# A change to a kernel

A Trainium2 kernel in raw Bass for eight cores. Each change is traced through the code before it is run; then its result is given, and at the end why.

## The inputs

From the reference program:

~~~python
kernel_name = 'mk_seq_postln_d1_jaxref_2048_b321e4'
~~~

The reference program's inputs, by name, type and shape, before any split over the cores:

~~~text
L0_attn_hidden_states: float32 [8, 2048, 2048]
L0_attn_q_a_w: float32 [1536, 2048]
L0_attn_q_a_ln_w: float32 [1536]
L0_attn_q_b_w: float32 [3072, 1536]
L0_attn_kv_a_w: float32 [576, 2048]
L0_attn_kv_a_ln_w: float32 [512]
L0_attn_kv_b_w: float32 [4096, 512]
L0_attn_o_w: float32 [2048, 2048]
L0_ffn_gate_w: float32 [5632, 2048]
L0_ffn_up_w: float32 [5632, 2048]
L0_ffn_down_w: float32 [2048, 5632]
L0_ffn_gate_s: float32 [5632]
L0_ffn_up_s: float32 [5632]
L0_ffn_down_s: float32 [2048]
~~~

## The kernel

This version passes the check below. Parts that the changes do not touch are left out, as marked.

~~~python
import numpy as np
from contextlib import ExitStack
import concourse.bass as bass
import concourse.mybir as mybir
from concourse.bass_utils import run_bass_kernel_spmd
F32 = mybir.dt.float32
BF16 = mybir.dt.bfloat16
AX = mybir.AxisListType.X
AF = mybir.ActivationFunctionType
ALU = mybir.AluOpType
D = 2048
H = 16
NOPE, ROPE, VD = 128, 64, 128
QHD = NOPE + ROPE
QL = 1536
LAT = 512
KVA = LAT + ROPE
INTER = 5632
EPS_RMS = 1e-6
EPS_LN = 1e-5
DC = D // 128
QLC = QL // 128
LATC = LAT // 128
IC = INTER // 128
HALF = IC // 2
NEG = -1.0e30
def after(eng, sem, count):
    if count > 0:
        eng.wait_ge(sem, count)
def open_sems(nc, es, names):
    return [es.enter_context(nc.semaphore(n)) for n in names.split()]
def latent(nc, io, T, S):
    NP = S // 512
    NX = 7
    NR = 3
    with ExitStack() as es:
        def sb(name, shape, dt=BF16):
            return es.enter_context(nc.sbuf_tensor(name, list(shape), dt))
        OX, Qp, c_fm, kpe_lo, cI, cMask = T["OX"], T["Qp"], T["c_fm"], T["kpe_lo"], T["cI"], T["cMask"]
        rqa = sb("rqa_fm", [128, QLC * S])
        qln, kln = T["qln_c"], T["kln_c"]
        qa_w = [OX[:, j * D:(j + 1) * D] for j in range(QLC)]
        kv_w = [OX[:, (QLC + j) * D:(QLC + j + 1) * D] for j in range(LATC)]
# ... lines 44 to 62 stand in the diff
        t1, t2 = sq, [accC, accQ]
        raw = [kraw[:].bitcast(BF16)[:, i * 512:(i + 1) * 512] for i in range(2)]
        w_in = open_sems(nc, es, " ".join(f"l_w{j}" for j in range(LATC + 1 + QLC)))
        x_in = open_sems(nc, es, " ".join(f"l_x{j}" for j in range(NX)))
        qb_in = open_sems(nc, es, " ".join(f"l_qb{j}" for j in range(NR)))
        (consts, casts, kc_in, init, xquad, c_mm, k_mm, q_mm, sumc_mm, rot_mm, sumq_mm, sqc, accc, sqq, accq, rqa_ok,
         msc, rootc, rc_ok, c_out, kraw_ok, kr1, kr2, kpe_ok, msq, rootq, rbc_ok, prod, q_out, raw_ok, qrot, r1, r2,
         r3) = open_sems(
            nc, es, "l_consts l_casts l_kc_in l_init l_xquad l_c_mm l_k_mm l_q_mm l_sumc_mm l_rot_mm l_sumq_mm l_sqc"
# ... lines 72 to 77 left out
        with nc.Block(no_gpsimd_drain=True) as blk:
            @blk.gpsimd
            def _(gp):
                def load_x(n):
                    m = n - NX
                    if m >= 0:
                        if m % 4 == 3:
                            gp.wait_ge(q_mm, QLC * (m // 4 + 1))
                        else:
                            gp.wait_ge(xquad, 3 * (m // 4) + m % 4 + 1)
                    gp.dma_start(out=xq[n % NX], in_=io["xq"][n]).then_inc(x_in[n % NX], 16)
                gp.dma_start(out=kv_w[0], in_=io["kva_t"][0]).then_inc(w_in[0], 16)
                for n in range(4):
                    load_x(n)
                for j in range(1, LATC):
                    gp.dma_start(out=kv_w[j], in_=io["kva_t"][j]).then_inc(w_in[j], 16)
                gp.dma_start(out=pe_w, in_=io["kpe_t"]).then_inc(w_in[LATC], 16)
                for j in range(QLC):
                    gp.dma_start(out=qa_w[j], in_=io["qa_t"][j]).then_inc(w_in[LATC + 1 + j], 16)
                for n in range(4, 7):
                    load_x(n)
                gp.dma_start(out=cI[:], in_=io["ident"]).then_inc(casts, 16)
                gp.dma_start(out=cMask[:], in_=io["mask"]).then_inc(casts, 16)
                gp.dma_start(out=cRotT[:], in_=io["rotT"]).then_inc(casts, 16)
                gp.dma_start(out=cosf[:], in_=io["cos_fm2"]).then_inc(casts, 16)
                gp.dma_start(out=sinf[:], in_=io["sin_fm2"]).then_inc(casts, 16)
                for n in range(7, 4 * NP):
                    load_x(n)
                for n, ch in enumerate(chunks):
                    after(gp, prod, NP * (n - NR + 1))
                    gp.dma_start(out=qbw[n % NR][:], in_=io["qb_t"][ch]).then_inc(qb_in[n % NR], 16)
            @blk.sync
            def _(sp):
                sp.dma_start(out=qln[:], in_=io["qaln_cols"]).then_inc(consts, 16)
                sp.dma_start(out=kln[:], in_=io["kvln_cols"]).then_inc(consts, 16)
                sp.dma_start(out=rot32[:], in_=io["rotT"]).then_inc(consts, 16)
                for t in range(NP):
                    after(sp, kpe_ok, t)
                    sp.dma_start(out=kcos[:], in_=io["cos_fm2"][0:64, t * 512:(t + 1) * 512]).then_inc(kc_in, 16)
                    sp.dma_start(out=ksin[:], in_=io["sin_fm2"][0:64, t * 512:(t + 1) * 512]).then_inc(kc_in, 16)
            @blk.tensor
            def _(pe):
                def group(t, ps, w, width, done, last=False):
                    for d in range(DC):
# ... lines 122 to 124 left out
                        mm = pe.matmul(ps, w[:, d * width:(d + 1) * width], xq[n % NX][:, (d % 4) * 512:(d % 4 + 1) * 512],
# ... lines 126 to 184 left out
            def _(act):
                act.wait_ge(consts, 48)
                for t in range(NP):
# ... lines 188 to 202 left out
                    for j in range(QLC):
# ... lines 204 to 218 left out
                        act.activation(rqa[:, j * S + t * 512:j * S + (t + 1) * 512], pQ[m % 2][:], AF.Copy,
                                       scale=qln[:, j:j + 1]).then_inc(rqa_ok, 1)
# ... lines 221 to 230 left out
            def _(dve):
# ... lines 232 to 278 left out
                def finish_rope(m):
                    _, ch, piece = items[m]
# ... lines 281 to 290 left out
                for m, (n, ch, piece) in enumerate(items):
                    tok = slice(piece * 512, (piece + 1) * 512)
                    if m == 0:
                        norm_q(NP - 1)
                        dve.wait_ge(rbc_ok, NP)
                    dve.wait_ge(prod, m + 1)
                    if ch < 16:
                        dve.tensor_mul(OX[:, ch * S + piece * 512:ch * S + (piece + 1) * 512], pC[m % 4][:],
                                       rbc[:, tok]).then_inc(q_out, 1)
                    else:
                        dve.wait_ge(raw_ok, pe_count(m) + 1)
                        dve.tensor_mul(t1[pe_count(m) % 2][:], pC[m % 4][:], cosf[:, tok]).then_inc(q_out, 1)
# ... lines 303 to 307 left out
def attention(nc, io, T, S):
    TC, NP = S // 128, S // 512
    NE, ND = 4, 4
    ROWS = H * TC
    with ExitStack() as es:
        def sb(name, shape, dt=BF16):
# ... lines 314 to 323 stand in the diff
        stat = sb("astat", [128, 4 * 8], F32)
        pD = [ps(f"pD{i}", [128, 1024]) for i in range(3)]
        pM = [ps(f"pM{i}", [128, 512]) for i in range(2)]
        cI, cMask, c_fm, OX, Qp = T["cI"], T["cMask"], T["c_fm"], T["OX"], T["Qp"]
        kpe = [T["kpe_lo"], sb("kpe_hi", [128, S])]
        kw_in = open_sems(nc, es, "a_kw0 a_kw1")
        vw_in = open_sems(nc, es, "a_vw0 a_vw1")
        (score, mx, negmax, expd, summed, rsum, diag, turned, t_act, t_dve, kprod, k_out, vprod, v_out, pv, o_out,
         khi_in, khi_zero) = open_sems(
            nc, es, "a_score a_mx a_negmax a_expd a_summed a_rsum a_diag a_turned a_t_act a_t_dve a_kprod a_k_out"
# ... lines 334 to 339 left out
        def seg0(r):
            return (r // TC) * segs[TC] + segs[r % TC]
# ... lines 342 to 373 left out
        with nc.Block(no_gpsimd_drain=True) as blk:
            @blk.gpsimd
            def _(gp):
                def diagonal(r):
                    gp.wait_ge(rsum, r + 1)
                    if r >= ND:
                        gp.wait_ge(turned, gr0(r - ND + 1))
                    c0 = 8 * (r % 4)
                    gp.tensor_scalar_mul(Dg[r % ND][:], cI[:], stat[:, c0 + 5:c0 + 6]).then_inc(diag, 1)
                def load_weights(h):
                    after(gp, kprod, NP * (h - 1))
                    gp.dma_start(out=kw[h % 2][:], in_=io["kvbk_l"][h]).then_inc(kw_in[h % 2], 16)
                    if h % 2 == 0:
                        after(gp, vprod, 8 * (h // 2 - 1))
                        gp.dma_start(out=vw[(h // 2) % 2][:], in_=io["kvbv_p"][h // 2]).then_inc(vw_in[(h // 2) % 2], 16)
# ... lines 389 to 399 stand in the diff
                def take_bank(b):
                    if freed[b] is not None:
                        pe.wait_ge(*freed[b])
                    return b
                def keys(h, j):
                    b = take_bank(bank_of["k", h, j])
                    pe.wait_ge(kw_in[h % 2], 16 * (h // 2 + 1))
                    for l in range(LATC):
                        mm = pe.matmul(pM[b][:], kw[h % 2][:, l * 128:(l + 1) * 128],
                                       c_fm[:, l * S + j * 512:l * S + (j + 1) * 512],
                                       start=(l == 0), stop=(l == LATC - 1))
                    mm.then_inc(kprod, 1)
                    freed[b] = (k_out, h * NP + j + 1)
                def values(p, j):
                    b = take_bank(bank_of["v", p, j])
                    pe.wait_ge(vw_in[p % 2], 16 * (p // 2 + 1))
                    for t in (2 * j, 2 * j + 1):
                        for l in range(LATC):
                            mm = pe.matmul(pM[b][:, (t % 2) * 256:(t % 2 + 1) * 256],
# ... lines 419 to 423 left out
                def scores(r, g):
# ... lines 425 to 432 left out
                    for c in range(g * 1024, g * 1024 + width(qc, g), 512):
# ... lines 434 to 441 left out
                        mm = pe.matmul(bank, Qp[:, pch * S + qc * 128:pch * S + (qc + 1) * 128],
                                       kpe[h // 8][:, c:c + n], start=False, stop=True)
                    mm.then_inc(score, 1)
                def transposes(s, g):
                    r = s - 3
                    if not 0 <= r < ROWS or g >= ngr[r % TC]:
                        return
                    qc = r % TC
                    b = take_bank(bank_of[r, g])
                    pe.wait_ge(diag, r + 1)
                    for kt in range(4 * g, min(4 * g + 4, qc + 1)):
                        mm = pe.matmul(pM[b][:, (kt % 4) * 128:(kt % 4 + 1) * 128], E[r % NE][:, kt * 128:(kt + 1) * 128],
                                       Dg[r % ND][:], start=True, stop=True)
                    mm.then_inc(turned, 1)
                    freed[b] = (t_dve, dve0(r) + g // 2 + 1) if g % 2 else (t_act, act0(r) + g // 2 + 1)
                def apply(s, half):
# ... lines 458 to 467 left out
                    for kt in range(half * 2 * (qb + 1), (half + 1) * 2 * (qb + 1)):
                        q0 = max(0, kt - 4 * qb) * 128
                        v0 = kt * 256 + (h % 2) * 128
                        mm = pe.matmul(pM[0][:, q0:512], vt[(h // 2) % 2][:, v0:v0 + 128],
# ... lines 472 to 491 left out
            def _(act):
                def copy_turned(s, g):
                    r = s - 3
                    if not 0 <= r < ROWS or g >= ngr[r % TC]:
                        return
                    qc, n = r % TC, r // 4
                    k = min(4, qc + 1 - 4 * g)
                    act.wait_ge(turned, gr0(r) + g + 1)
                    after(act, pv, n - 1)
                    dst = PT[n % 2][:].rearrange("p (k q) -> p k q", q=512)
                    act.copy(dst[:, 4 * g:4 * g + k, (qc % 4) * 128:(qc % 4 + 1) * 128],
                             pM[bank_of[r, g]][:, 0:k * 128].rearrange("p (k q) -> p k q", q=128)).then_inc(t_act, 1)
                def exponentials(r, g):
                    if not 0 <= r < ROWS or g >= nseg[r % TC]:
                        return
                    qc, c0 = r % TC, 8 * (r % 4)
# ... lines 508 to 512 left out
                    act.activation(E[r % NE][:, g * 1024:g * 1024 + n], pD[i % 3][:, 0:n], AF.Exp,
                                   bias=stat[:, c0 + 2:c0 + 3],
                                   accum_out=stat[:, c0 + 3 + g:c0 + 4 + g]).then_inc(expd, 1)
# ... lines 516 to 529 left out
            def _(dve):
# ... lines 531 to 533 left out
                def copy_turned(s, g):
                    r = s - 3
                    if not 0 <= r < ROWS or g >= ngr[r % TC]:
                        return
                    qc, n = r % TC, r // 4
                    k = min(4, qc + 1 - 4 * g)
                    dve.wait_ge(turned, gr0(r) + g + 1)
                    after(dve, pv, n - 1)
                    dst = PT[n % 2][:].rearrange("p (k q) -> p k q", q=512)
                    dve.tensor_copy(dst[:, 4 * g:4 * g + k, (qc % 4) * 128:(qc % 4 + 1) * 128],
                                    pM[bank_of[r, g]][:, 0:k * 128].rearrange("p (k q) -> p k q", q=128)).then_inc(t_dve, 1)
                def row_max(r, g):
                    if r >= ROWS or g >= nseg[r % TC]:
                        return
                    qc, c0 = r % TC, 8 * (r % 4)
# ... lines 549 to 557 left out
                def inverse_sum(r):
                    if not 0 <= r < ROWS:
                        return
                    qc, c0 = r % TC, 8 * (r % 4)
                    dve.wait_ge(expd, seg0(r) + nseg[qc])
                    tot = stat[:, c0 + 3:c0 + 4]
                    if nseg[qc] == 2:
                        dve.tensor_add(tot, tot, stat[:, c0 + 4:c0 + 5]).then_inc(summed, 1)
                        dve.wait_ge(summed, longs(r) + 1)
                    after(dve, diag, r - 3)
                    dve.reciprocal(stat[:, c0 + 5:c0 + 6], tot).then_inc(rsum, 1)
                dve.memset(kpe[1][0:64, :], 0.0).then_inc(khi_zero, 1)
                for j in range(NP):
                    key_piece(0, j)
                for s in range(SLOTS):
                    row_max(s, 0)
                    inverse_sum(s - 2)
                    copy_turned(s, 1)
                    row_max(s, 1)
# ... lines 577 to 710 stand in the diff
    HT = GT // 2
    DP = D // 512
    QT = IC // 4
    R = 6
    PG = 2 * IC + DP * QT
    QE = QT - 5
# ... lines 717 to 723 stand in the diff
        sil = [sb(f"sil{i}", [128, HT], F32) for i in range(2)]
        gates = sb("gates_sb", [128, IC], F32)
        ups = sb("ups_sb", [128, IC], F32)
        bst = sb("bst", [128, TB * DP * 6], F32)
# ... lines 728 to 733 stand in the diff
        x1_rows, x2_rows = T["x1_rows"], T["x2_rows"]
        slots = open_sems(nc, es, " ".join(f"f_w{i}" for i in range(R)))
        rows_in = open_sems(nc, es, "f_row0 f_row1 f_row2 f_row3")
        spill = open_sems(nc, es, "f_spill0 f_spill1")
        (scales, gate_mm, up_mm, down_q, down_mm, silu, hdn, evict, added, stat, x1_in, mean_var, var_ok, root, rstd_ok,
# ... lines 739 to 744 stand in the diff
                return OXf[:, s * 1024:s * 1024 + 512]
            return OXf[:, tc * D + dp * 512:tc * D + (dp + 1) * 512]
        def row0(i):
            return OXf[:, i * 4096:(i + 1) * 4096].rearrange("p (a b) -> p a b", a=4)[:, :, 0:512]
# ... lines 749 to 754 stand in the diff
                        grp, i = m // PG, m % PG
                        if i < 2 * IC:
                            gp.wait_ge(gate_mm if i % 2 == 0 else up_mm, 2 * (grp * IC + i // 2) + 2)
                        else:
                            dp, q = (i - 2 * IC) // QT, (i - 2 * IC) % QT
                            if q == QT - 1:
                                gp.wait_ge(down_mm, TB * (grp * DP + dp + 1))
                            else:
                                gp.wait_ge(down_q, (grp * DP + dp) * (QT - 1) + q + 1)
                    i = n % PG
                    if i < 2 * IC:
                        src = io["gate_l"][i // 2] if i % 2 == 0 else io["up_l"][i // 2]
                    else:
                        src = io["down_q"][i - 2 * IC]
                    gp.dma_start(out=ring[n % R][:], in_=src).then_inc(slots[n % R], 16)
            @blk.sync
# ... lines 771 to 777 stand in the diff
                        sp.dma_start(
                            out=x1p[:].rearrange("p (t c) -> p t c", t=TB),
                            in_=x1_rows[grp * GT:(grp + 1) * GT, dp * 512:(dp + 1) * 512].rearrange(
                                "(t p) c -> p t c", p=128)).then_inc(x1_in, 16)
                        if grp == 0:
                            for tc in range(TB):
                                sp.wait_ge(stat, TB * dp + tc + 1)
                                sp.dma_start(out=x2_rows[tc * 128:(tc + 1) * 128, dp * 512:(dp + 1) * 512],
                                             in_=piece(0, dp, tc)).then_inc(spill[dp % 2], 16)
                    if grp == 0:
                        sp.wait_ge(spill[0], 16 * TB * DP // 2)
                        sp.wait_ge(spill[1], 16 * TB * DP // 2)
# ... lines 790 to 794 left out
                        for tc in range(TB):
                            sp.wait_ge(row_ok, tc + 1)
                            sp.dma_start(out=out_hbm[tc * 128:(tc + 1) * 128, :].rearrange("p (a b) -> p a b", a=4),
                                         in_=row0(tc % 4)).then_inc(stored, 16)
                            if tc + 4 < TB:
                                sp.wait_ge(stored, 16 * (tc + 1))
                                load_row(tc + 4)
                for tc in range(TB):
                    sp.wait_ge(row_ok, TB + tc + 1)
                    sp.dma_start(out=out_hbm[GT + tc * 128:GT + (tc + 1) * 128, 0:D // 2],
                                 in_=OXf[:, tc * D:tc * D + D // 2]).then_inc(stored, 16)
                sp.wait_ge(stored, 16 * 2 * TB)
            @blk.tensor
# ... lines 808 to 813 stand in the diff
                        for j, (freed, done) in enumerate(((silu, gate_mm), (hdn, up_mm))):
                            n = grp * PG + 2 * ii + j
                            take_tile(n)
                            for half in range(2):
                                b = b0 + 2 * j + half
                                if ii >= 2:
                                    pe.wait_ge(freed, 2 * (k - 2) + half + 1)
                                elif grp > 0:
                                    pe.wait_ge(evict, TB * (grp * DP - 1) + b + 1)
                                c0 = grp * GT + half * HT
                                for d in range(DC):
                                    mm = pe.matmul(P[b][:], ring[n % R][:, d * 128:(d + 1) * 128],
# ... lines 826 to 831 stand in the diff
                            n = grp * PG + 2 * IC + dp * QT + q
                            take_tile(n)
                            for hf in range(2):
                                for i4 in range(4):
                                    ii = 4 * q + i4
                                    for tc in range(4 * hf, 4 * hf + 4):
                                        if ii == 0 and dp > 0:
                                            pe.wait_ge(evict, TB * (grp * DP + dp - 1) + tc + 1)
                                        elif ii == 0 and tc % 4 == 0:
                                            pe.wait_ge(hdn, 2 * (grp * IC + IC - 1 + hf))
                                        mm = pe.matmul(P[tc][:], h_fm[:, ii * GT + tc * 128:ii * GT + (tc + 1) * 128],
                                                       ring[n % R][:, i4 * 512:(i4 + 1) * 512],
                                                       start=(ii == 0), stop=(ii == IC - 1))
                                        if ii == IC - 1:
                                            mm.then_inc(down_mm, 1)
                            if q < QT - 1:
                                mm.then_inc(down_q, 1)
                for tc in range(TB):
                    for q in range(QE, QT):
                        n = NG * PG - QT + q
                        if tc == 0:
                            take_tile(n)
                        for i4 in range(4):
                            ii = 4 * q + i4
                            mm = pe.matmul(P[tc][:], h_fm[:, ii * GT + tc * 128:ii * GT + (tc + 1) * 128],
                                           ring[n % R][:, i4 * 512:(i4 + 1) * 512], start=False, stop=(ii == IC - 1))
# ... lines 858 to 868 stand in the diff
                                           scale=gates[:, ii:ii + 1]).then_inc(silu, 1)
                    if grp == 0:
                        act.wait_ge(var_ok, 1)
                        act.activation(rstd[:], rstd[:], AF.Sqrt).then_inc(root, 1)
                for tc in range(TB):
                    col = rstd[:, tc:tc + 1]
                    act.wait_ge(var_ok, tc + 2)
                    act.activation(col, col, AF.Sqrt).then_inc(root, 1)
                    row = OXf[:, tc * D + D // 2:(tc + 1) * D]
                    act.wait_ge(nmr_ok, tc + 2)
                    act.activation(row, row, AF.Identity, bias=nmr[:, tc:tc + 1], scale=col).then_inc(row_act, 1)
                    act.wait_ge(row_act, tc + 1)
                    act.dma_start(out=out_hbm[GT + tc * 128:GT + (tc + 1) * 128, D // 2:D],
                                  in_=row).then_inc(stored_act, 16)
# ... lines 883 to 891 stand in the diff
                            dve.wait_ge(silu, m + 1)
                            dve.scalar_tensor_tensor(
                                h_fm[:, ii * GT + half * HT:ii * GT + (half + 1) * HT], P[4 * (ii % 2) + 2 + half][:],
                                ups[:, ii:ii + 1], sil[half][:], op0=ALU.mult, op1=ALU.mult).then_inc(hdn, 1)
                        if grp > 0 and ii % 4 == 3 and ii // 4 < TB:
                            tc = ii // 4
                            dve.wait_ge(rows_in[tc % 4], 16 * (tc // 4 + 1))
                            dve.tensor_scalar(row0(tc % 4), row0(tc % 4), mv[:, 2 * tc:2 * tc + 1],
                                              rstd[:, tc:tc + 1], op0=ALU.subtract, op1=ALU.mult).then_inc(row_ok, 1)
                    if grp > 0:
                        dve.wait_ge(stored, 16 * TB)
                    for dp in range(DP - grp):
# ... lines 904 to 906 left out
                        for tc in range(TB):
                            dve.wait_ge(down_mm, e + tc + 1)
                            dve.tensor_tensor(piece(grp, dp, tc), P[tc][:], dsb[:, dp * 512:(dp + 1) * 512],
                                              ALU.mult).then_inc(evict, 1)
# ... lines 911 to 919 left out
                    if grp == 0:
# ... lines 921 to 925 left out
                        var = mv[:].rearrange("p (t c) -> p t c", c=2)[:, :, 1]
# ... lines 927 to 930 left out
                        mean = mv[:].rearrange("p (t c) -> p t c", c=2)[:, :, 0]
# ... lines 932 to 956 left out
def build_program(S=2048):
# ... lines 958 to 968 left out
    io = {k: nc.dram_tensor(k, s, F32, kind="ExternalInput").ap() for k, s in shapes.items()}
    out_hbm = nc.dram_tensor("out", [S, D], F32, kind="ExternalOutput").ap()
    with ExitStack() as es:
        def sb(stack, name, shape, dt=BF16, **kw):
            return stack.enter_context(nc.sbuf_tensor(name, list(shape), dt, **kw))
        T = {"x1_rows": nc.dram_tensor("x1_rows", [S, D], BF16).ap(),
             "x2_rows": nc.dram_tensor("x2_rows", [S // 2, D], F32).ap()}
        T["cI"] = sb(es, "cI", [128, 128])
        T["cMask"] = sb(es, "cMask", [128, 128])
        T["stats"] = sb(es, "stats", [128, 22], F32)
# ... lines 979 to 994 stand in the diff
    qb = inputs["L0_attn_q_b_w"]
    kvb = inputs["L0_attn_kv_b_w"]
    gate_w = inputs["L0_ffn_gate_w"]
    up_w = inputs["L0_ffn_up_w"]
    down_w = inputs["L0_ffn_down_w"]
    o_w = inputs["L0_attn_o_w"]
    d = {}
    d["qa_t"] = ac(inputs["L0_attn_q_a_w"].reshape(QLC, 128, DC, 128).transpose(0, 3, 2, 1).reshape(QLC, 128, D))
# ... lines 1003 to 1050 left out
def kernel(**inputs):
    x = np.asarray(inputs["L0_attn_hidden_states"])
    B, S, _ = x.shape
# ... lines 1054 to 1065 left out
~~~

## The check

Each version is built for the chip and then run in the instruction-level simulator with its race detector on. The run must end, and the outputs must be finite and agree with the reference within bounds. A version can fail by a data race, a semaphore race, a deadlock, NaN or inf, wrong values, a read of memory that it has not written, or a refusal by the build. The simulator fills memory that was never written with NaN and refuses most reads of bytes that still belong to an earlier tile.

## Change 1, to the kernel above

~~~diff
--- before.py
+++ after.py
@@ -44,19 +44,22 @@
         pe_w = Qp[:, 0:DC * ROPE]
         x0 = DC * ROPE
         xq = [Qp[:, x0 + i * 2048:x0 + (i + 1) * 2048] for i in range(NX)]
-        qbw = [sb(f"qbw{i}", [128, QL]) for i in range(NR)]
-        cosf = sb("cosf", [128, S])
-        sinf = sb("sinf", [128, S])
+        free = T["spare"]
+        qbw = [free[:, i * QL:(i + 1) * QL] for i in range(NR)]
+        f0 = NR * QL
+        cosf = free[:, f0:f0 + S]
+        sinf = free[:, f0 + S:f0 + 2 * S]
         cRotT = sb("cRotT", [128, 128])
         rot32 = sb("rot32", [128, 128], F32)
         ones = sb("ones32", [128, 128], F32)
-        rbc = sb("rbc", [128, S], F32)
-        kcos = sb("kcos", [64, 512], F32)
+        rbc = free[:, f0 + 2 * S:f0 + 4 * S].bitcast(F32)
+        f1 = f0 + 4 * S
+        kcos = Qp[0:64, 7 * S + 1024:8 * S].bitcast(F32)
         ksin = sb("ksin", [64, 512], F32)
-        kraw = sb("kraw", [128, 512], F32)
-        accC = sb("accC", [128, 512], F32)
-        accQ = sb("accQ", [128, 512], F32)
-        sq = [sb(f"sq{i}", [128, 512], F32) for i in range(2)]
+        kraw = free[:, f1:f1 + 1024].bitcast(F32)
+        accC = free[:, f1 + 1024:f1 + 2048].bitcast(F32)
+        accQ = free[:, f1 + 2048:f1 + 3072].bitcast(F32)
+        sq = [free[:, f1 + 3072 + i * 1024:f1 + 4096 + i * 1024].bitcast(F32) for i in range(2)]
         rc = sb("rc", [128, 512], F32)
         P = [es.enter_context(nc.psum_tensor(f"pL{b}", [128, 512], F32)) for b in range(8)]
         pC, pK, pS, pQ = P[0:4], P[4], P[5], P[6:8]
@@ -314,10 +317,12 @@
             return es.enter_context(nc.sbuf_tensor(name, list(shape), dt))
         def ps(name, shape):
             return es.enter_context(nc.psum_tensor(name, list(shape), F32))
-        kfm = [sb(f"kfm{i}", [128, S]) for i in range(2)]
-        vt = [sb(f"vt{i}", [128, TC * 256]) for i in range(2)]
+        free = T["spare"][:, 2 * D:]
+        kfm = [free[:, i * S:(i + 1) * S] for i in range(2)]
+        vt = [free[:, 2 * S + i * TC * 256:2 * S + (i + 1) * TC * 256] for i in range(2)]
         kw = [sb(f"kw{i}", [128, LAT]) for i in range(2)]
-        vw = [sb(f"vw{i}", [128, LATC * 256]) for i in range(2)]
+        f0 = 2 * S + 2 * TC * 256
+        vw = [free[:, f0 + i * LATC * 256:f0 + (i + 1) * LATC * 256] for i in range(2)]
         E = [sb(f"E{i}", [128, S]) for i in range(NE)]
         PT = [sb(f"PT{i}", [128, TC * 512]) for i in range(2)]
         Dg = [sb(f"Dg{i}", [128, 128]) for i in range(ND)]
@@ -389,11 +394,27 @@
                 gp.dma_start(out=kpe[1][64:128, :], in_=kpe[0][0:64, :]).then_inc(khi_in, 16)
                 for h in range(3):
                     load_weights(h)
+                def load_out(hv):
+                    gp.dma_start(out=T["h_fm"][:, hv * D:(hv + 1) * D], in_=io["ow_l"][hv]).then_inc(T["ow_in"], 16)
                 for r in range(ROWS):
                     diagonal(r)
+                    if r == 9 * TC + 4:
+                        gp.wait_ge(khi_in, 16)
+                        gp.wait_ge(score, seg0(9 * TC))
+                        for hv in (13, 14, 4):
+                            load_out(hv)
+                    if r > 9 * TC and r % TC == 8:
+                        h = r // TC - 1
+                        gp.wait_ge(score, seg0((h + 1) * TC))
+                        load_out(5 + h - 8)
+                    if r == TC * (H - 1) + 4:
+                        gp.wait_ge(kprod, H * NP)
+                        gp.wait_ge(vprod, H * 4)
+                        for hv in range(4):
+                            load_out(hv)
                     if r % TC == TC - 1 and r // TC + 3 < H:
                         load_weights(r // TC + 3)
-                gp.wait_ge(khi_in, 16)
+                gp.wait_ge(T["ow_in"], 16 * len(T["ow_early"]))
             @blk.tensor
             def _(pe):
                 freed = [None, None]
@@ -577,134 +598,8 @@
                     copy_turned(s, 3)
                     for h, j in keys_at(s):
                         key_piece(h, j)
-def out_projection(nc, io, T, S):
+def output_and_ffn(nc, io, T, S, out_hbm):
     TC = S // 128
-    with ExitStack() as es:
-        def sb(name, shape, dt=BF16):
-            return es.enter_context(nc.sbuf_tensor(name, list(shape), dt))
-        ow = sb("ow_bf", [128, DC * D])
-        x2 = sb("x2", [128, D], F32)
-        x1tm = [sb(f"x1tm{i}", [128, D]) for i in range(2)]
-        xst = [sb(f"xst4_{i}", [128, D], F32) for i in range(2)]
-        junk = sb("junk4", [128, D])
-        own = [sb(f"stg_a4{i}", [128, 1024], F32) for i in range(2)]
-        pOP = es.enter_context(nc.psum_tensor("pOP", [128, D], F32))
-        pTR = es.enter_context(nc.psum_tensor("pTR4", [128, 512], F32))
-        stage, stats, cI, OX = T["stage"], T["stats"], T["cI"], T["OX"]
-        (st0, st1, cast, own0, own1, own_cast, x_in0, x_in1, prod, resid, sums, negmean, mean, square, var, recip,
-         root, applied, xpose, xevict, x1_st0, x1_st1) = open_sems(
-            nc, es, "a4_st0 a4_st1 a4_cast a4_own0 a4_own1 a4_own_cast a4_x_in0 a4_x_in1 a4_prod a4_resid a4_sums"
-            " a4_negmean a4_mean a4_square a4_var a4_recip a4_root a4_applied a4_xpose a4_xevict a4_x1_st0 a4_x1_st1")
-        x1_st = [x1_st0, x1_st1]
-        landed, own_landed, x_in = [st0, st1], [own0, own1], [x_in0, x_in1]
-        with nc.Block(no_gpsimd_drain=True) as blk:
-            @blk.sync
-            def _(sp):
-                n = 0
-                for d in range(0, DC, 2):
-                    for c in range(0, D, 512):
-                        after(sp, cast, n - 1)
-                        sp.dma_start(out=stage[n % 2][:], in_=io["ow_l"][d][:, c:c + 512]).then_inc(landed[n % 2], 16)
-                        n += 1
-            @blk.gpsimd
-            def _(gp):
-                def store(t):
-                    gp.wait_ge(applied, t + 1)
-                    gp.dma_start(out=T["x1_rows"][t * 128:(t + 1) * 128, :],
-                                 in_=x1tm[t % 2][:]).then_inc(x1_st[t % 2], 16)
-                for t in range(TC):
-                    after(gp, resid, t - 1)
-                    gp.dma_start(out=xst[t % 2][:], in_=io["x"][t * 128:(t + 1) * 128, :]).then_inc(x_in[t % 2], 16)
-                    if t > 0:
-                        store(t - 1)
-                store(TC - 1)
-                for par in range(2):
-                    gp.wait_ge(x1_st[par], 16 * (TC // 2))
-            @blk.tensor
-            def _(pe):
-                def transposes(t):
-                    pe.wait_ge(applied, t + 1)
-                    for d4 in range(4):
-                        after(pe, xevict, 4 * t + d4)
-                        for dd in range(4):
-                            c = (d4 * 4 + dd) * 128
-                            mm = pe.matmul(pTR[:, dd * 128:(dd + 1) * 128], x1tm[t % 2][:, c:c + 128], cI[:],
-                                           start=True, stop=True)
-                        mm.then_inc(xpose, 1)
-                for t in range(TC):
-                    after(pe, resid, t)
-                    for hv in range(DC):
-                        if t == 0:
-                            if hv % 2 == 0:
-                                pe.wait_ge(cast, 4 * (hv // 2 + 1))
-                            else:
-                                pe.wait_ge(own_cast, 2 * (hv // 2 + 1))
-                        for j in range(4):
-                            mm = pe.matmul(pOP[:, j * 512:(j + 1) * 512],
-                                           OX[:, hv * S + t * 128:hv * S + (t + 1) * 128],
-                                           ow[:, hv * D + j * 512:hv * D + (j + 1) * 512],
-                                           start=(hv == 0), stop=(hv == DC - 1))
-                    mm.then_inc(prod, 1)
-                    if t > 0:
-                        transposes(t - 1)
-                transposes(TC - 1)
-            @blk.scalar
-            def _(act):
-                m = 0
-                for d in range(1, DC, 2):
-                    for c in range(0, D, 1024):
-                        after(act, own_cast, m - 1)
-                        act.dma_start(out=own[m % 2][:], in_=io["ow_l"][d][:, c:c + 1024]).then_inc(own_landed[m % 2], 16)
-                        act.wait_ge(own_landed[m % 2], 16 * (m // 2 + 1))
-                        act.copy(ow[:, d * D + c:d * D + c + 1024], own[m % 2][:]).then_inc(own_cast, 1)
-                        m += 1
-                for t in range(TC):
-                    act.wait_ge(negmean, t + 1)
-                    act.wait_ge(resid, t + 1)
-                    after(act, root, t)
-                    act.activation(junk[:], x2[:], AF.Square, bias=stats[:, 11:12],
-                                   accum_out=stats[:, 12:13]).then_inc(square, 1)
-                    act.wait_ge(recip, t + 1)
-                    act.activation(stats[:, 13:14], stats[:, 13:14], AF.Sqrt).then_inc(root, 1)
-            @blk.vector
-            def _(dve):
-                def evict(t):
-                    for d4 in range(4):
-                        dve.wait_ge(xpose, 4 * t + d4 + 1)
-                        dve.tensor_copy(bass.AP(OX, d4 * 4 * S + t * 128, [[DC * S, 128], [S, 4], [1, 128]]),
-                                        pTR[:].rearrange("p (a b) -> p a b", a=4)).then_inc(xevict, 1)
-                n = 0
-                for d in range(0, DC, 2):
-                    for c in range(0, D, 512):
-                        dve.wait_ge(landed[n % 2], 16 * (n // 2 + 1))
-                        dve.tensor_copy(ow[:, d * D + c:d * D + c + 512], stage[n % 2][:]).then_inc(cast, 1)
-                        n += 1
-                for t in range(TC):
-                    if t > 0:
-                        evict(t - 1)
-                    dve.wait_ge(prod, t + 1)
-                    dve.wait_ge(x_in[t % 2], 16 * (t // 2 + 1))
-                    after(dve, applied, t)
-                    dve.tensor_add(x2[:], pOP[:], xst[t % 2][:]).then_inc(resid, 1)
-                    dve.wait_ge(resid, t + 1)
-                    dve.reduce_sum(stats[:, 10:11], x2[:], axis=AX).then_inc(sums, 1)
-                    dve.wait_ge(sums, t + 1)
-                    dve.tensor_scalar_mul(stats[:, 11:12], stats[:, 10:11], -1.0 / D).then_inc(negmean, 1)
-                    dve.tensor_scalar_mul(stats[:, 14:15], stats[:, 10:11], 1.0 / D).then_inc(mean, 1)
-                    dve.wait_ge(square, t + 1)
-                    dve.tensor_scalar(stats[:, 13:14], stats[:, 12:13], 1.0 / D, EPS_LN,
-                                      op0=ALU.mult, op1=ALU.add).then_inc(var, 1)
-                    dve.wait_ge(var, t + 1)
-                    dve.reciprocal(stats[:, 13:14], stats[:, 13:14]).then_inc(recip, 1)
-                    dve.wait_ge(root, t + 1)
-                    dve.wait_ge(mean, t + 1)
-                    if t > 1:
-                        dve.wait_ge(xpose, 4 * (t - 1))
-                        dve.wait_ge(x1_st[t % 2], 16 * (t // 2))
-                    dve.tensor_scalar(x1tm[t % 2][:], x2[:], stats[:, 14:15], stats[:, 13:14],
-                                      op0=ALU.subtract, op1=ALU.mult).then_inc(applied, 1)
-                evict(TC - 1)
-def ffn(nc, io, T, S, out_hbm):
     NG = 2
     GT = S // NG
     TB = GT // 128
@@ -717,7 +612,7 @@
     with ExitStack() as es:
         def sb(name, shape, dt=BF16):
             return es.enter_context(nc.sbuf_tensor(name, list(shape), dt))
-        h_fm = sb("h_fm", [128, IC * GT])
+        h_fm = T["h_fm"]
         ring = [sb(f"fw{i}", [128, D]) for i in range(R)]
         x1p = sb("x1p", [128, TB * 512])
         dsb = sb("dsb", [128, D], F32)
@@ -728,6 +623,14 @@
         mv = sb("mv", [128, TB * 2], F32)
         rstd = sb("rstd", [128, TB], F32)
         nmr = sb("nmr", [128, TB], F32)
+        ow = [h_fm[:, i * D:(i + 1) * D] for i in range(DC)]
+        c0 = DC * D
+        y = [h_fm[:, c0 + i * 2 * D:c0 + (i + 1) * 2 * D].bitcast(F32) for i in range(2)]
+        y_bf = [h_fm[:, c0 + 4 * D + i * D:c0 + 4 * D + (i + 1) * D] for i in range(2)]
+        xst = [x1p[:].bitcast(F32), dsb[:]]
+        st1 = sb("st1", [128, 2 * 24], F32)
+        mv1 = sb("mv1", [128, 4], F32)
+        rs1 = sb("rs1", [128, 4], F32)
         P = [es.enter_context(nc.psum_tensor(f"pF{b}", [128, 512], F32)) for b in range(8)]
         OX = T["OX"]
         OXf = OX[:].bitcast(F32)
@@ -739,6 +642,16 @@
          nmr_ok, row_ok, row_act, stored, stored_act) = open_sems(
             nc, es, "f_scales f_gate_mm f_up_mm f_down_q f_down_mm f_silu f_hdn f_evict f_added f_stat f_x1_in"
             " f_mean_var f_var_ok f_root f_rstd_ok f_nmr_ok f_row_ok f_row_act f_stored f_stored_act")
+        (ow_late, x_in0, x_in1, y_mm, y_sum, y_stat, y_mv, y_var, y_root, y_rs, y_nm, y_ok, y_turn, y_act, y_dve, st0,
+         st1_) = open_sems(
+            nc, es, "o_late o_x_in0 o_x_in1 o_y_mm o_y_sum o_y_stat o_y_mv o_y_var o_y_root o_y_rs o_y_nm o_y_ok o_y_turn"
+            " o_y_act o_y_dve o_x1_st0 o_x1_st1")
+        x_in, x1_st = [x_in0, x_in1], [st0, st1_]
+        cI = T["cI"]
+        order = [hv for hv in T["ow_early"]] + [hv for hv in range(DC) if hv not in T["ow_early"]]
+        late = [hv for hv in range(DC) if hv not in T["ow_early"]]
+        def turned_to(t, g):
+            return OX[:].rearrange("p (d t) -> p d t", t=S)[:, 4 * g:4 * g + 4, t * 128:(t + 1) * 128]
         def piece(grp, dp, tc):
             if grp == 0:
                 s = (dp * TB + tc) % DC
@@ -749,6 +662,8 @@
         with nc.Block(no_gpsimd_drain=True) as blk:
             @blk.gpsimd
             def _(gp):
+                for hv in late:
+                    gp.dma_start(out=ow[hv], in_=io["ow_l"][hv]).then_inc(ow_late, 16)
                 for n in range(NG * PG):
                     m = n - R
                     if m >= 0:
@@ -771,7 +686,18 @@
             def _(sp):
                 sp.dma_start(out=gates[:], in_=io["gates_c"]).then_inc(scales, 16)
                 sp.dma_start(out=ups[:], in_=io["ups_c"]).then_inc(scales, 16)
+                for t in range(TC + 1):
+                    if t < TC:
+                        after(sp, y_sum, 4 * (t - 1))
+                        sp.dma_start(out=xst[t % 2], in_=io["x"][t * 128:(t + 1) * 128, :]).then_inc(x_in[t % 2], 16)
+                    if t > 0:
+                        sp.wait_ge(y_ok, t)
+                        sp.dma_start(out=x1_rows[(t - 1) * 128:t * 128, :],
+                                     in_=y_bf[(t - 1) % 2]).then_inc(x1_st[(t - 1) % 2], 16)
+                sp.wait_ge(y_sum, 4 * TC)
                 sp.dma_start(out=dsb[:], in_=io["downs_b"]).then_inc(scales, 16)
+                for par in range(2):
+                    sp.wait_ge(x1_st[par], 16 * (TC // 2))
                 for grp in range(NG):
                     for dp in range(DP):
                         after(sp, added, TB * (grp * DP + dp))
@@ -808,6 +734,31 @@
             def _(pe):
                 def take_tile(n):
                     pe.wait_ge(slots[n % R], 16 * (n // R + 1))
+                def transposes(t, g):
+                    pe.wait_ge(y_ok, t + 1)
+                    m = 4 * t + g
+                    if m >= 2:
+                        pe.wait_ge(y_dve if g % 2 else y_act, m // 2)
+                    for i in range(4):
+                        mm = pe.matmul(P[6 + g % 2][:, i * 128:(i + 1) * 128],
+                                       y_bf[t % 2][:, (4 * g + i) * 128:(4 * g + i + 1) * 128], cI[:],
+                                       start=True, stop=True)
+                    mm.then_inc(y_turn, 1)
+                pe.wait_ge(T["ow_in"], 16 * len(T["ow_early"]))
+                for t in range(TC):
+                    for j in range(4):
+                        u = 4 * t + j
+                        after(pe, y_sum, u - 5)
+                        for i, hv in enumerate(order):
+                            if u == 0 and hv == late[0]:
+                                pe.wait_ge(ow_late, 16 * len(late))
+                            mm = pe.matmul(P[u % 6][:], OX[:, hv * S + t * 128:hv * S + (t + 1) * 128],
+                                           ow[hv][:, j * 512:(j + 1) * 512], start=(i == 0), stop=(i == DC - 1))
+                        mm.then_inc(y_mm, 1)
+                        if t > 0 and j in (1, 2):
+                            transposes(t - 1, 2 * j - 2)
+                            transposes(t - 1, 2 * j - 1)
+                pe.wait_ge(y_sum, 4 * TC)
                 for grp in range(NG):
                     for ii in range(IC):
                         k, b0 = grp * IC + ii, 4 * (ii % 2)
@@ -826,6 +777,12 @@
                                                    OX[:, d * S + c0:d * S + c0 + HT],
                                                    start=(d == 0), stop=(d == DC - 1))
                                 mm.then_inc(done, 1)
+                            if k == 0:
+                                transposes(TC - 1, 2 * j)
+                                transposes(TC - 1, 2 * j + 1)
+                        if k == 0:
+                            pe.wait_ge(y_act, 2 * TC)
+                            pe.wait_ge(y_dve, 2 * TC)
                     for dp in range(DP):
                         last = grp == NG - 1 and dp == DP - 1
                         for q in range(QE if last else QT):
@@ -858,11 +815,30 @@
                     mm.then_inc(down_mm, 1)
             @blk.scalar
             def _(act):
+                def copy_turned(t, g):
+                    act.wait_ge(y_turn, 4 * t + g + 1)
+                    act.copy(turned_to(t, g), P[6][:].rearrange("p (a b) -> p a b", a=4)).then_inc(y_act, 1)
+                for t in range(TC):
+                    c = 2 * (t % 2)
+                    if t > 0:
+                        copy_turned(t - 1, 0)
+                        copy_turned(t - 1, 2)
+                    act.wait_ge(y_var, t + 1)
+                    act.activation(rs1[:, c:c + 1], rs1[:, c:c + 1], AF.Sqrt).then_inc(y_root, 1)
+                    act.wait_ge(y_nm, t + 1)
+                    if t >= 2:
+                        act.wait_ge(y_turn, 4 * (t - 1))
+                        act.wait_ge(x1_st[t % 2], 16 * (t // 2))
+                    act.activation(y_bf[t % 2], y[t % 2], AF.Identity, bias=rs1[:, c + 1:c + 2],
+                                   scale=rs1[:, c:c + 1]).then_inc(y_ok, 1)
                 act.wait_ge(scales, 48)
                 for grp in range(NG):
                     for ii in range(IC):
                         for half in range(2):
                             m = 2 * (grp * IC + ii) + half
+                            if m == 2:
+                                copy_turned(TC - 1, 0)
+                                copy_turned(TC - 1, 2)
                             act.wait_ge(gate_mm, m + 1)
                             after(act, hdn, m - 1)
                             act.activation(sil[half][:], P[4 * (ii % 2) + half][:], AF.Silu,
@@ -883,9 +859,37 @@
                 act.wait_ge(stored_act, 16 * TB)
             @blk.vector
             def _(dve):
+                def copy_turned(t, g):
+                    dve.wait_ge(y_turn, 4 * t + g + 1)
+                    dve.tensor_copy(turned_to(t, g), P[7][:].rearrange("p (a b) -> p a b", a=4)).then_inc(y_dve, 1)
+                for t in range(TC):
+                    b, c = t % 2, 2 * (t % 2)
+                    dve.wait_ge(x_in[b], 16 * (t // 2 + 1))
+                    after(dve, y_ok, t - 1)
+                    for j in range(4):
+                        u, cols = 4 * t + j, slice(j * 512, (j + 1) * 512)
+                        dve.wait_ge(y_mm, u + 1)
+                        dve.tensor_add(y[b][:, cols], P[u % 6][:], xst[b][:, cols]).then_inc(y_sum, 1)
+                        dve.wait_ge(y_sum, u + 1)
+                        dve.bn_stats(st1[:, b * 24 + j * 6:b * 24 + (j + 1) * 6], y[b][:, cols]).then_inc(y_stat, 1)
+                        if t > 0 and j in (1, 2):
+                            copy_turned(t - 1, 2 * j - 1)
+                    dve.wait_ge(y_stat, 4 * (t + 1))
+                    dve.bn_aggr(mv1[:, c:c + 2], st1[:, b * 24:(b + 1) * 24]).then_inc(y_mv, 1)
+                    dve.wait_ge(y_mv, t + 1)
+                    dve.tensor_scalar(rs1[:, c:c + 1], mv1[:, c + 1:c + 2], 1.0, EPS_LN,
+                                      op0=ALU.mult, op1=ALU.add).then_inc(y_var, 1)
+                    dve.wait_ge(y_root, t + 1)
+                    dve.reciprocal(rs1[:, c:c + 1], rs1[:, c:c + 1]).then_inc(y_rs, 1)
+                    dve.wait_ge(y_rs, t + 1)
+                    dve.scalar_tensor_tensor(rs1[:, c + 1:c + 2], mv1[:, c:c + 1], -1.0, rs1[:, c:c + 1],
+                                             op0=ALU.mult, op1=ALU.mult).then_inc(y_nm, 1)
+                copy_turned(TC - 1, 1)
                 dve.wait_ge(scales, 48)
                 for grp in range(NG):
                     for ii in range(IC):
+                        if grp == 0 and ii == 1:
+                            copy_turned(TC - 1, 3)
                         for half in range(2):
                             m = 2 * (grp * IC + ii) + half
                             dve.wait_ge(up_mm, m + 1)
@@ -979,16 +983,14 @@
         T["qln_c"] = sb(es, "qln_c", [128, QLC], F32)
         T["kln_c"] = sb(es, "kln_c", [128, LATC], F32)
         T["OX"] = sb(es, "OX", [128, DC * S], side="right")
-        with ExitStack() as phA:
-            T["c_fm"] = sb(phA, "c_fm", [128, LATC * S])
-            T["kpe_lo"] = sb(phA, "kpe_lo", [128, S])
-            T["Qp"] = sb(phA, "Qp", [128, 8 * S])
-            latent(nc, io, T, S)
-            attention(nc, io, T, S)
-        with ExitStack() as phO:
-            T["stage"] = [sb(phO, f"stage{i}", [128, 512], F32) for i in range(2)]
-            out_projection(nc, io, T, S)
-        ffn(nc, io, T, S, out_hbm)
+        T["ow_in"] = open_sems(nc, es, "ow_in")[0]
+        T["h_fm"] = h_fm = sb(es, "h_fm", [128, IC * S // 2])
+        T["c_fm"], T["kpe_lo"], T["Qp"] = h_fm[:, 0:4 * D], h_fm[:, 4 * D:5 * D], h_fm[:, 5 * D:13 * D]
+        T["spare"] = h_fm[:, 13 * D:]
+        T["ow_early"] = [13, 14, 4, 5, 6, 7, 8, 9, 10, 11, 0, 1, 2, 3]
+        latent(nc, io, T, S)
+        attention(nc, io, T, S)
+        output_and_ffn(nc, io, T, S, out_hbm)
     return nc
 def _host_prep(inputs, S=2048):
     ac = np.ascontiguousarray
~~~

### Trace

**Step 1. Hunks in order.**
- Latent: `qbw`, `cosf`, `sinf`, `rbc`, `kraw`, `accC`, `accQ`, `sq` become views of `T["spare"]`; `kcos` becomes a view of `Qp`.
- Attention buffers: `kfm`, `vt`, `vw` become views of `T["spare"][:, 2 * D:]`.
- Attention gpsimd: `load_out` fills 14 `ow` tiles on `ow_in`; the `khi_in` wait moves.
- `out_projection` is removed; `output_and_ffn` begins, with `h_fm` shared.
- New views `ow`, `y`, `y_bf`, `xst`; new `st1`, `mv1`, `rs1` and 17 semaphores.
- gpsimd loads late tiles; sync loads x and stores `x1_rows`.
- PE: projection on banks 0-5, transposes on 6 and 7, last tile inside FFN k=0.
- ACT and DVE: layer norm and turned copies.
- Build: one `h_fm`, with views cut from it.

**Step 2. Layout.** `h_fm` has 44*1024 = 45056 columns = 22D. `c_fm` is 0-4D, `kpe_lo` 4D-5D, `Qp` 5D-13D, `spare` 13D-22D (18432 columns). Latent uses 4608 + 8192 + 5*1024 = 17920. Attention uses 4096 + 8192 + 2048 = 14336 = 7D, exactly 15D-22D. Projection uses `ow` 0-16D, `y` 16D-20D, `y_bf` 20D-22D. All fit.

**Step 3. `kcos`.** `xq` ends at 1024 + 7*2048 = 15360, where `kcos` begins (7*2048+1024), 1024 columns = 512 fp32. Does it collide with roped queries in `Qp`? Those are chunk writes made late in the phase, and the last `kcos` load follows `kpe_ok` 3. The exact lines of both uses are left out; no printed line conflicts.

**Step 4. Space.** Persistent bytes: 256+256+88+48+16 = 664, OX 65536, `h_fm` 90112. Attention adds `kw` 2048, `E` 16384, `PT` 32768, `Dg` 1024, `stat` 128, `kpe_hi` 4096 = 56448. The sum is 212760. The Trainium skill's SBUF page gives 224 KiB less 16 KiB = 212992. It fits, but narrowly. Latent holds 49152+256+512+512+2048+2048 = 54528, smaller. The FFN is about 202 KB.

**Step 5. Early loads.** At r=148 gpsimd waits `khi_in` 16 and `seg0(144)`. Tiles 13 and 14 are unused in attention; tile 4 is `kpe_lo`, last read by head 7. At r=152, h=8 and tile 5 is `Qp` chunk 0. `kpe[h // 8]` with eight chunks suggests heads 0 and 8 share it (the `pch` line is left out), so `seg0(144)` frees it. The last such trip is r=248: h=14, tile 11. At r=244, `kprod` 64 and `vprod` 64 free `c_fm`. Could that wait hang? The existing weight load at r=207 wants `kprod` 56, keys through head 13 at the end of head 12, so keys run a head ahead; head 15's should exist by about row 239. `keys_at` is left out. Loads: 3+7+4 = 14, matching 224.

**Step 6. Projection on PE.** `u % 6` reuses a bank six pieces later; `y_sum >= u-5` covers its eviction. Tile 12 comes first among the late ones and waits `ow_late` 32 for both. Transpose m waits m//2 evictions: at m=2 one ACT copy, at m=61 thirty DVE copies, correct. Turned copies overwrite OX tile t-1 after `y_turn`, which follows that tile's projection; the TensorE page says matmuls complete in program order.

**Step 7. Layer norm.** At t=2 DVE waits `y_ok` 1 before reusing `y[0]`, `st1`, `rs1`. The chain `y_mv`, `y_var`, `y_root`, `y_rs`, `y_nm` passes each value once. ACT reuses `y_bf[0]` at t=2 after `y_turn` 4 and `x1_st[0]` 16, so the transposes and the store of tile 0 are finished. At t=15 it waits `x1_st[1]` 112, seven stores. `tensor_add` takes one PSUM operand.

**Step 8. Tail deadlock.** PE issues gate 0, transposes (15,0) and (15,1), up 0, then (15,2), which needs `y_act` 31. ACT at m=2 makes that copy after `gate_mm` 2, already issued. DVE copies (15,1) before `scales`, giving `y_dve` 31. PE then waits 32 and 32 before banks 6 and 7 are used by ii=1. DVE reaches its ii=1 copy after `up_mm` 2, issued before. `scales` 48 needs SP, which needs only `y_ok` 16 and `y_sum` 64. It closes.

**Step 9. x buffers.** `xst[0]` is `x1p` (8192 bytes = 2048 fp32), `xst[1]` is `dsb`. Load t waits `y_sum >= 4*(t-1)`. The scale load and the `x1p` reload follow `y_sum` 64. `x1_rows` is read after both `x1_st` reach 128. These close.

**Step 10. `h_fm` rewritten by the FFN.** DVE writes columns `ii*1024` up. `ow` was last read by earlier PE work, covered by `up_mm`. `y` (ii 32-39) was last read by ACT, covered by `silu`. `y_bf[0]` is columns 40960-43007 (ii 40, 41), `y_bf[1]` ii 42, 43. PE's reads are covered by `y_turn`. The other readers are SP's stores, `in_=y_bf[(t - 1) % 2]`, completing on `x1_st`. Who orders the stores of tiles 14 and 15 before DVE's write at ii=40? ACT's last waits cover only tiles 12 and 13. SP waits for 128, but its next signal is `x1_in`, and no wait in the ii loop of group 0 names it; the loop's DVE waits are `up_mm`, `silu`, `y_turn`. ACT there waits `gate_mm`, `hdn`, `y_turn`; PE waits `slots`, `silu`, `hdn`, `y_ok`, `y_act`, `y_dve`; the ring waits `gate_mm`, `up_mm`.

**Step 11. Does `scales` 48 cover it?** The `dsb` load is issued on SP after the last store, but before the `x1_st` waits, so it does not carry their completion. The DMA page says a later descriptor's completion on one engine's queue implies that earlier ones finished reading, which could protect the bytes on silicon when both use the same 16 rings. It also says that the completion semaphore is the ordering an author has and that completion is not FIFO per issuing engine. By semaphores, the store's read and DVE's write are unordered.

**Step 12. Weighing.** Arithmetic, banks, counts and tail order close; space is narrow. The standing fault is the write-after-read on `y_bf`: the stores of tiles 14 and 15 against `h_fm` writes at ii 40-43. In time they lie far apart, so values would be right, but a detector that asks for a semaphore path should report it. If it credits queue order, the kernel passes. The forecast is a data race.

Verdict before the run: it fails with a data race (chance of passing: 42 in 100).

### Result

The version passed the check. It also gave the right result on a Trainium2 chip.

## Why change 1 passed

A near version read memory that it had not written, or went out of bounds:

~~~text
RuntimeError: Attempt to read data for sbuf tensor h_fm (id: 54) accessed memory that's potentially conflicting with
  - ow_extra (line 972, 
~~~

From that version to this one (the hunks that bear on the fault; 2 others are left out):

~~~diff
--- before.py
+++ after.py
@@ -391,5 +396,5 @@
                     load_weights(h)
                 def load_out(hv):
-                    gp.dma_start(out=T["ow_tile"][hv], in_=io["ow_l"][hv]).then_inc(T["ow_in"], 16)
+                    gp.dma_start(out=T["h_fm"][:, hv * D:(hv + 1) * D], in_=io["ow_l"][hv]).then_inc(T["ow_in"], 16)
                 for r in range(ROWS):
                     diagonal(r)
@@ -608,5 +613,5 @@
         def sb(name, shape, dt=BF16):
             return es.enter_context(nc.sbuf_tensor(name, list(shape), dt))
-        h_fm = sb("h_fm", [128, IC * GT])
+        h_fm = T["h_fm"]
         ring = [sb(f"fw{i}", [128, D]) for i in range(R)]
         x1p = sb("x1p", [128, TB * 512])
@@ -980,15 +985,10 @@
         T["OX"] = sb(es, "OX", [128, DC * S], side="right")
         T["ow_in"] = open_sems(nc, es, "ow_in")[0]
-        with ExitStack() as phA:
-            T["c_fm"] = sb(phA, "c_fm", [128, LATC * S])
-            T["kpe_lo"] = sb(phA, "kpe_lo", [128, S])
-            T["Qp"] = sb(phA, "Qp", [128, 8 * S])
-            latent(nc, io, T, S)
-            extra = sb(phA, "ow_extra", [128, 2 * D])
-            T["ow_tile"] = ([T["c_fm"][:, i * D:(i + 1) * D] for i in range(4)] + [T["kpe_lo"][:]]
-                            + [T["Qp"][:, i * D:(i + 1) * D] for i in range(8)]
-                            + [extra[:, i * D:(i + 1) * D] for i in range(2)])
-            T["ow_early"] = [13, 14, 4, 5, 6, 7, 8, 9, 10, 11, 0, 1, 2, 3]
-            attention(nc, io, T, S)
+        T["h_fm"] = h_fm = sb(es, "h_fm", [128, IC * S // 2])
+        T["c_fm"], T["kpe_lo"], T["Qp"] = h_fm[:, 0:4 * D], h_fm[:, 4 * D:5 * D], h_fm[:, 5 * D:13 * D]
+        T["spare"] = h_fm[:, 13 * D:]
+        T["ow_early"] = [13, 14, 4, 5, 6, 7, 8, 9, 10, 11, 0, 1, 2, 3]
+        latent(nc, io, T, S)
+        attention(nc, io, T, S)
         output_and_ffn(nc, io, T, S, out_hbm)
     return nc
~~~

The change lays three phases over one allocation. Its easiest break is the handover of the early-loaded `o_proj` tiles from attention to the projection. The lines that keep it right are `T["h_fm"] = h_fm = sb(es, "h_fm", [128, IC * S // 2])`, entered on the outer stack, and `h_fm = T["h_fm"]` in `output_and_ffn`. `load_out` writes `T["h_fm"][:, hv * D:(hv + 1) * D]`, and `ow[hv]` reads the same columns of the same tensor, after `ow_in` reaches 224.

The near version wrote those tiles through `T["ow_tile"]`, views of `c_fm`, `kpe_lo`, `Qp` and `ow_extra` on `phA`, and then read them through a new `h_fm = sb("h_fm", [128, IC * GT])`. The message says that a read of `h_fm` met bytes still held for `ow_extra`. Tiles 13 and 14 lay there, and tile 13 is first in `ow_early`, so the projection's first matmul is the likely reader. The deciding rule comes from the message and the stated check: bytes belong to the tensor that wrote them.

With one owner, only ordering remains: `khi_in` 16 and `seg0(144)` before tiles 13, 14 and 4, `seg0(144)` again before 5, later score counts before 6 to 11, and `kprod` 64 with `vprod` 64 before 0 to 3.

The trace in hindsight. Step 12 made the wrong forecast, from what steps 10 and 11 had found. Step 10 asked who orders the stores `in_=y_bf[(t - 1) % 2]` before DVE's writes at ii 40 to 43 and found no wait. Step 11 called the two unordered by semaphores, and step 12 called that the standing fault and assumed that the detector would report it, although step 11 had cited the DMA page's statement that a later descriptor's completion on one engine's queue means earlier ones finished reading. The printed code supplies that later DMA: `sp.dma_start(out=dsb[:], in_=io["downs_b"]).then_inc(scales, 16)` follows the last stores on SP, and DVE waits `scales` 48. That argument needs both DMAs on the same rings; 128-partition tiles give k = 16 each. The passing version still has this arrangement. Whether the detector credits the queue order, the pass alone does not show.

Step 2 checked that the layout fits but did not name what single ownership protects, the fault which the near version met. Step 8's phrase "PE issues gate 0, transposes (15,0) and (15,1)" and its counts hold.

To carry over. When raw tensors are merged so that data loaded in one phase is read in the next, check that writer and reader go through the same allocation. For a DMA read later overwritten, follow later DMAs on its queue and rings to a waited semaphore before calling it unordered.
